# A change to a kernel

A Trainium2 kernel in raw Bass. Each change is traced through the code before it is run; then its result is given, and at the end why.

## The inputs

From the reference program:

~~~python
kernel_name = 'mk_conv_seq_d4_conv_nchw16_30ab2a'
~~~

The reference program's inputs, by name, type and shape:

~~~text
x: float32 [4, 16, 512, 512]
L0_conv_pos_w: float32 [16, 1, 3, 3]
L0_conv_pos_b: float32 [16]
L0_conv_alpha1: float32 [1, 1, 16]
L0_conv_beta1: float32 [1, 1, 16]
L0_conv_color1: float32 [16, 16]
L0_conv_qkv_w: float32 [48, 16]
L0_conv_qkv_b: float32 [48]
L0_conv_proj_w: float32 [16, 16]
L0_conv_proj_b: float32 [16]
L0_conv_alpha2: float32 [1, 1, 16]
L0_conv_beta2: float32 [1, 1, 16]
L0_conv_color2: float32 [16, 16]
L0_conv_fc1_w: float32 [64, 16]
L0_conv_fc1_b: float32 [64]
L0_conv_fc2_w: float32 [16, 64]
L0_conv_fc2_b: float32 [16]
L1_conv_alpha_param: float32 []
L1_conv_beta_param: float32 []
L2_conv_w1: float32 [16, 16, 3, 3]
L2_conv_b1: float32 [16]
L2_conv_w2: float32 [16, 16, 3, 3]
L2_conv_b2: float32 [16]
L3_conv_w1: float32 [16, 16, 3, 3]
L3_conv_b1: float32 [16]
L3_conv_w2: float32 [16, 16, 3, 3]
L3_conv_b2: float32 [16]
~~~

## The kernel

This version passes the check below. Parts that the changes do not touch are left out, as marked.

~~~python
from contextlib import ExitStack
import concourse.bass as bass
from concourse import mybir
F32 = mybir.dt.float32
F32R = mybir.dt.float32r
ALU = mybir.AluOpType
ACT = mybir.ActivationFunctionType
AX = mybir.AxisListType
STEPS = 10
def attention_stage(nc, x, dst, wt, DST_PAD=2):
    P = 128
    B, C, HP, WP = x.shape
    H, W = HP - 2, WP - 2
# ... lines 14 to 16 left out
    WR = P // C
# ... lines 18 to 25 left out
    with ExitStack() as ctx:
        def sb(n, shape):
            return ctx.enter_context(nc.sbuf_tensor("att_" + n, shape, F32))
        def sem(n):
            return ctx.enter_context(nc.semaphore("att_" + n))
        def psum(n, shape):
            return ctx.enter_context(nc.psum_tensor("att_" + n, shape, F32))
# ... lines 33 to 65 left out
        q_made, k_made, v_made = sem("q_made"), sem("k_made"), sem("v_made")
# ... lines 67 to 74 left out
        def wait(eng, s, value):
            if not isinstance(value, int) or value > 0:
                eng.wait_ge(s, value)
# ... lines 78 to 87 left out
        block = ctx.enter_context(nc.Block())
        @block.sync
        def _(sp):
# ... lines 91 to 118 left out
        def _(pe):
# ... lines 120 to 164 left out
            def fc1(i, par, j):
                if not there(i):
                    return
                bank = 1 - j % 2
# ... lines 169 to 199 left out
            def value(i, par):
# ... lines 201 to 234 left out
            def slot(i, par):
                o = 1 - par
                turn(i, 0, 0)
                scores(i, par, 2)
                turn(i, 0, 1)
                fc1(i - 1, o, 0)
                values(i, par, 0)
                fc1(i - 1, o, 1)
                turn(i, 1, 0)
                query(i + 1, o)
                scores(i, par, 3)
                turn(i, 1, 1)
                key(i + 1, o)
                values(i, par, 1)
                fc1(i - 1, o, 2)
                turn(i, 2, 0)
                scores(i + 1, o, 0)
                turn(i, 2, 1)
                fc1(i - 1, o, 3)
                values(i, par, 2)
                value(i + 1, o)
                turn(i, 3, 0)
                scores(i + 1, o, 1)
                turn(i, 3, 1)
                fc2(i - 2, par, (0,))
                values(i, par, 3)
                fc2(i - 2, par, (1, 2, 3))
                project(i)
            every_slot(pe, slot)
        @block.scalar
        def _(act):
            act.wait_ge(w_ready, 1)
            def move_t(i, rg, half):
# ... lines 268 to 270 left out
                if half == 0:
                    wait(act, pv_made, i * 4 + (rg - 1))
                ws = slice(half * (WC // 2), (half + 1) * (WC // 2))
                act.activation(pt[:, rg % 2, ws].rearrange("p w n -> p (w n)"), ps_t[:, :, :].rearrange("p w n -> p (w n)"),
                               ACT.Copy).then_inc(t_copied, 1)
# ... lines 276 to 281 left out
            def move_h(i, par, j):
# ... lines 283 to 285 left out
                if j == 0:
                    wait(act, f2_made, i - 1)
                act.activation(hid[:, par, j, :], ps_m[1 - j % 2][:, :], ACT.Copy).then_inc(h_copied, 1)
# ... lines 289 to 296 left out
            def split_k(i, par):
                if not there(i):
                    return
                act.wait_ge(k_made, i + 1)
# ... lines 301 to 314 left out
            def move_o(i):
# ... lines 316 to 318 left out
                act.activation(o_sb[:, :], ps_o[:, :], ACT.Identity, bias=b_qkv[:, 2:3]).then_inc(o_copied, 1)
            def gelu(i, par):
# ... lines 321 to 323 left out
                act.activation(hid[:, par].rearrange("p j t -> p (j t)"), hid[:, par].rearrange("p j t -> p (j t)"),
                               ACT.Gelu, bias=b_fc1[:, 0:1]).then_inc(gelu_done, 1)
            def to_rows(i, par):
                if not there(i):
                    return
                if par == 0:
                    wait(act, out_stored, i * (8 * WR))
                act.wait_ge(y_done, i + 1)
                act.activation(out_rows[:, :, par * CW:(par + 1) * CW].rearrange("p y (w x) -> p w y x", x=WS),
                               y_sb[:, :].rearrange("p (w y x) -> p w y x", y=WS, x=WS), ACT.Copy).then_inc(row_copied, 1)
            def slot(i, par):
                o = 1 - par
                move_t(i, 0, 0)
                exps(i, 1)
                move_t(i, 0, 1)
                move_h(i - 1, o, 0)
                move_h(i - 1, o, 1)
                to_rows(i - 3, o)
                exps(i, 2)
                move_t(i, 1, 0)
                split_q(i + 1, o)
                move_t(i, 1, 1)
                split_k(i + 1, o)
                move_h(i - 1, o, 2)
                exps(i, 3)
                move_t(i, 2, 0)
                move_t(i, 2, 1)
                move_h(i - 1, o, 3)
                split_v(i + 1, o)
                move_t(i, 3, 0)
                exps(i + 1, 0)
                move_t(i, 3, 1)
                move_o(i)
                gelu(i - 1, o)
                act.preload_act_table_set("exp_and_others")
            every_slot(act, slot)
        @block.gpsimd
        def _(pool):
            def norm(i, rg):
                if not there(i):
                    return
                pool.wait_ge(rec_done, i * 4 + (rg + 1))
                pool.tensor_tensor(pr[:, rg], pr[:, rg], rs[:, rg, :].unsqueeze(2).to_broadcast([P, WC * HEADS, N]),
                                   ALU.mult).then_inc(norm_done, 1)
            def slot(i, par):
                norm(i, 1)
                norm(i, 2)
                norm(i, 3)
                norm(i + 1, 0)
            every_slot(pool, slot)
        @block.vector
        def _(dve):
# ... lines 376 to 378 left out
            dve.tensor_scalar(fc1_al[:, :, :], fc1_raw[:, :, :], alpha2, None, ALU.mult).then_inc(setup, 1)
# ... lines 380 to 383 left out
            dve.tensor_tensor(b_qkv[:, :], ps_m[0][:, 0:3], b_qkv_in, ALU.add).then_inc(setup, 1)
            dve.wait_ge(setup, 3)
            dve.tensor_scalar(q_bias[:, :], q_scale, b_qkv[:, 0:1], None, ALU.mult)
            dve.tensor_scalar(k_bias[:, :], head_mask, b_qkv[:, 1:2], None, ALU.mult).then_inc(w_ready, 1)
            dve.wait_ge(w_ready, 1)
            def conv(i, par, steps):
                if not there(i):
                    return
                for st in steps:
                    dy, dx = TAPS[st] if st < len(TAPS) else (1, 1)
                    view = xin[:, par, dy:dy + WS, dx:dx + CW]
                    if st == 0:
                        wait(dve, conv_step, i * STEPS_OF_CONV)
                        dve.wait_ge(x_in[par], (i + (2 - par)) * (8 * WR))
                        dve.tensor_scalar(acc[:, :, :], view, pos_w[:, 4:5], pos_b, ALU.mult, ALU.add).then_inc(conv_step, 1)
                        continue
                    dve.wait_ge(conv_step, i * STEPS_OF_CONV + st)
                    if st < len(TAPS):
                        dve.scalar_tensor_tensor(out=acc[:, :, :], in0=view, scalar=pos_w[:, 3 * dy + dx:3 * dy + dx + 1],
                                                 in1=acc[:, :, :], op0=ALU.mult, op1=ALU.add).then_inc(conv_step, 1)
                    else:
                        wait(dve, x2_done, i - 1)
                        turned = [a.rearrange("p y (w x) -> p w y x", x=WS) for a in (acc[:, :, :], view)]
                        dve.tensor_tensor(xs[:, par, :].rearrange("p (w y x) -> p w y x", y=WS, x=WS), *turned,
                                          ALU.add).then_inc(conv_step, 1)
            def top(i, rg):
# ... lines 410 to 414 left out
                wait(dve, t_made, i * 8 + (rg * 2 - 6))
                dve.wait_ge(max_done, i * 4 + (rg + 1))
                dve.tensor_tensor(pr[:, rg], sc, mx[:, rg, :].unsqueeze(2).to_broadcast([P, WC * HEADS, N]),
                                  ALU.subtract).then_inc(sub_done, 1)
            def total(i, rg):
# ... lines 420 to 422 left out
                dve.tensor_reduce(sm[:, rg, :], pr[:, rg], AX.X, ALU.add).then_inc(sum_done, 1)
                dve.wait_ge(sum_done, i * 4 + (rg + 1))
                dve.reciprocal(rs[:, rg, :], sm[:, rg, :]).then_inc(rec_done, 1)
            def residual(i, par):
# ... lines 427 to 429 left out
                wait(dve, y_done, i - 1)
                dve.scalar_tensor_tensor(out=x2[:, par, :], in0=ps_m[1][:, :], scalar=b_proj, in1=xs[:, par, :],
                                         op0=ALU.add, op1=ALU.add).then_inc(x2_done, 1)
            def finish(i, par):
# ... lines 434 to 436 left out
                wait(dve, row_copied, i)
                dve.scalar_tensor_tensor(out=y_sb[:, :], in0=ps_m[0][:, :], scalar=b_fc2, in1=x2[:, par, :],
                                         op0=ALU.add, op1=ALU.add).then_inc(y_done, 1)
            def slot(i, par):
                o = 1 - par
                residual(i - 1, o)
                total(i, 1)
                conv(i + 1, o, range(9, 10))
                top(i, 2)
                conv(i + 2, par, range(0, 1))
                total(i, 2)
                top(i, 3)
                conv(i + 2, par, range(1, 3))
                total(i, 3)
                conv(i + 2, par, range(3, 5))
                top(i + 1, 0)
                conv(i + 2, par, range(5, 6))
                conv(i + 2, par, range(6, 7))
                total(i + 1, 0)
                top(i + 1, 1)
                conv(i + 2, par, range(7, 9))
                finish(i - 2, par)
            every_slot(dve, slot)
def attention_weights(a):
    import numpy as np
    C, WR, HID = 16, 8, 64
# ... lines 463 to 476 left out
    vec = np.concatenate(
        [np.tile(a["pos_w"].reshape(C, 9), (WR, 1)), tile(a["pos_b"]), tile(a["alpha1"]), tile(a["beta1"]), tile(a["alpha2"]),
         tile(a["beta2"])] + [tile(a["qkv_b"][C * k:C * k + C]) for k in range(3)] +
# ... lines 480 to 483 left out
    return dict(
        color=np.stack([blocks(a["color1"]), blocks(a["color2"])], axis=1),
        qkv=np.stack([blocks(np.ascontiguousarray(qkv[C * k:C * k + C].T)) for k in range(3)], axis=1),
# ... lines 487 to 491 left out
def surface_consts():
    import numpy as np
    P = 128
# ... lines 495 to 502 left out
    for taps, div, weights in profiles.values():
        r = len(taps) // 2
        band = np.zeros((P, P), np.float32)
        for m in range(P):
            for o, v in enumerate(taps):
# ... lines 508 to 512 left out
def surface_mask(slots, edge_slot, halo, blocks, block_rows):
    import numpy as np
    m = np.zeros((128, slots), np.float32)
    m[halo:128 - halo, :] = 0.01
    m[:, edge_slot] = 0.0
    for b in range(blocks):
        m[b * block_rows + halo:(b + 1) * block_rows - halo, edge_slot] = 0.01
    return m
def surface_stage(nc, x1, u10, mats, mask, alpha_in, beta_in, STEPS):
    P = 128
    IMAGES, HP, W = x1.shape
    HALO = 2
    OWN = P - 2 * HALO
    KT = (HP - 2 * HALO) // OWN
    REST = HP - 2 * HALO - KT * OWN
    BLOCK = REST + 2 * HALO
    GI = 8
    HI = GI // 2
    GROUPS = IMAGES // GI
    UNITS = HI * KT + 1
    FIRST = HI // 2
    REST_UNIT = FIRST * KT
# ... lines 535 to 540 stand in the diff
        "A": [(-2, 4), (0, 5), (2, 4)],
        "B": [(-2, 6), (-1, 7), (1, 8), (2, 9)],
        "C": [(-2, 10), (-1, 11), (0, 12), (1, 11), (2, 10)],
    }
    def unit0(j):
        return j * KT + (1 if j >= FIRST else 0)
    with ExitStack() as ctx:
        def sb(name, shape, dt=F32):
            return ctx.enter_context(nc.sbuf_tensor(name, shape, dt))
        def sem(name):
            return ctx.enter_context(nc.semaphore(name))
        u = sb("surf_u", [P, UNITS, 2, W])
        parts = sb("surf_parts", [P, 2, 2, 2, W + 4], F32R)
        matf = sb("surf_matf", [P, NM, P])
        matr = sb("surf_matr", [P, NM, P], F32R)
        dt_mask = sb("surf_dt", [P, UNITS])
# ... lines 557 to 566 stand in the diff
        made = {n: sem("made_" + n) for n in "pqABC"}
# ... lines 568 to 579 stand in the diff
            return flat(bufs[n][:, par])
        def bank(name, par):
            return banks[(5 * par + list(TAPS).index(name)) % 4]
        def last_in_bank(j, par):
            names = list(TAPS)
            if j == 4:
                return names[0], 0
            o = 1 - par
            return names[max(x for x in range(5) if (5 * o + x) % 4 == (5 * par + j) % 4)], 1
        block = ctx.enter_context(nc.Block())
        @block.sync
        def _(sp):
            sp.dma_start(matf[:, :, :], mats).then_inc(init_loaded, 16)
            sp.dma_start(dt_mask[:, :], mask).then_inc(init_loaded, 16)
            sp.dma_start(ab[:, 0:1], alpha_in.to_broadcast([P, 1])).then_inc(init_loaded, 16)
            sp.dma_start(ab[:, 1:2], beta_in.to_broadcast([P, 1])).then_inc(init_loaded, 16)
            sp.wait_ge(init_done, 1)
            def landed(c):
                sp.wait_ge(moved, c)
                sp.sem_inc(batches, 1)
            def load_pair(g, j):
                for t in range(2):
                    img = g * GI + (j + t * HI)
                    for k in range(KT):
                        sp.dma_start(u[:, unit0(j) + k, t, :],
                                     x1[bass.ds(img, 1), OWN * k:OWN * k + P, :].rearrange("a p w -> p (a w)")).then_inc(moved, 16)
            def load_rests(g):
                for t in range(2):
                    for j in range(HI):
                        img = g * GI + (j + t * HI)
                        sp.dma_start(u[j * BLOCK:(j + 1) * BLOCK, REST_UNIT, t, :],
                                     x1[bass.ds(img, 1), OWN * KT:OWN * KT + BLOCK, :].rearrange("a p w -> p (a w)")).then_inc(moved, 16)
            def store_pair(g, j):
                for t in range(2):
                    img = g * GI + (j + t * HI)
                    for k in range(KT):
                        sp.dma_start(u10[bass.ds(img, 1), HALO + OWN * k:HALO + OWN * (k + 1), :].rearrange("a p w -> p (a w)"),
                                     u[HALO:P - HALO, unit0(j) + k, t, :]).then_inc(moved, 16)
            def store_rests(g):
                for t in range(2):
                    for j in range(HI):
                        img = g * GI + (j + t * HI)
                        sp.dma_start(u10[bass.ds(img, 1), HALO + OWN * KT:HALO + OWN * KT + REST, :].rearrange("a p w -> p (a w)"),
# ... lines 623 to 645 left out
            sp.sem_inc(unit_ready, KT)
# ... lines 647 to 653 left out
            sp.sem_inc(unit_ready, UNITS - KT)
# ... lines 655 to 657 left out
            def exchange(done, before):
                c = before
                for j in range(FIRST):
                    sp.wait_ge(updated, done + unit0(j) + KT)
                    c = c + 16 * exchange_pair(j)
                    landed(c)
                sp.wait_ge(updated, done + REST_UNIT + 1)
# ... lines 665 to 668 left out
                sp.sem_inc(unit_ready, STEP_A - 1)
                for j in range(FIRST, HI):
                    sp.wait_ge(updated, done + unit0(j) + KT)
# ... lines 672 to 674 left out
                sp.sem_inc(unit_ready, UNITS - STEP_A + 1)
            def boundary(g, done, before, load):
                c = before
                for j in range(FIRST):
                    sp.wait_ge(updated, done + unit0(j) + KT)
# ... lines 680 to 689 left out
                sp.wait_ge(updated, done + REST_UNIT + 1)
# ... lines 691 to 695 left out
                if load:
# ... lines 697 to 699 left out
                    sp.sem_inc(unit_ready, STEP_A)
                for j in range(FIRST, HI):
                    sp.wait_ge(updated, done + unit0(j) + KT)
# ... lines 703 to 712 left out
                if load:
                    sp.sem_inc(unit_ready, UNITS - STEP_A)
            BD = 16 * (2 * (loads_pair * HI + rests) + 2 * HI)
            GROUP_MOVES = (STEPS - 1) * EX + BD
            if GROUPS > 1:
                with sp.Fori(0, GROUPS - 1) as g:
                    with sp.Fori(0, STEPS - 1) as s:
                        exchange(g * (STEPS * UNITS) + s * UNITS, g * GROUP_MOVES + s * EX + n0)
                    boundary(g, g * (STEPS * UNITS) + (STEPS - 1) * UNITS, g * GROUP_MOVES + ((STEPS - 1) * EX + n0), True)
            last = GROUPS - 1
            with sp.Fori(0, STEPS - 1) as s:
                exchange(s * UNITS + last * STEPS * UNITS, s * EX + (last * GROUP_MOVES + n0))
            boundary(last, last * STEPS * UNITS + (STEPS - 1) * UNITS, last * GROUP_MOVES + (STEPS - 1) * EX + n0, False)
        @block.tensor
        def _(pe):
            pe.wait_ge(mats_round, 1)
            def unit(n, par, first):
                pe.wait_ge(lo_done, n + 1)
                for j, (name, taps) in enumerate(TAPS.items()):
                    ps = bank(name, par)
                    if not first or j == 4:
                        before, back = last_in_bank(j, par)
                        pe.wait_ge((clipped if before == "p" else copied)[before], n - back + 1)
                    count = 2 * len(taps)
                    for t in range(2):
                        i = 0
                        for off, mat in taps:
                            for part in range(2):
                                mm = pe.matmul(ps[:, t, :], matr[:, mat, :], parts[:, par, part, t, off + 2:off + 2 + W],
                                               start=(i == 0), stop=(i == count - 1))
                                i += 1
                    mm.then_inc(made[name], 1)
            unit(0, 0, True)
            unit(1, 1, False)
            with pe.Fori(2, TOTAL, 2) as n:
                unit(n, 0, False)
                unit(n + 1, 1, False)
# ... lines 750 to 811 stand in the diff
            dve.memset(u[:, REST_UNIT].rearrange("p t w -> p (t w)"), 0.0).then_inc(init_set, 1)
            dve.wait_ge(init_set, 2)
            dve.sem_inc(init_done, 1)
            dve.wait_ge(init_loaded, 64)
            dve.tensor_copy(matr[:, :, :], matf[:, :, :]).then_inc(mats_round, 1)
            dve.scalar_tensor_tensor(out=absab[:, :], in0=ab[:, :], scalar=-1.0, in1=ab[:, :], op0=ALU.mult, op1=ALU.max).then_inc(init_set, 1)
            dve.wait_ge(init_set, 3)
            CLIP = (10.0, -10.0, ALU.min, ALU.max)
            def low(n, o):
# ... lines 821 to 914 stand in the diff
    B, C, HP, W = src.shape
    PAD = 2
    H = HP - 2 * PAD
    M = C * ROUT
    NB = 4
    TILES = -(-H // ROUT)
    LOOPS = (TILES - 1) // NB
    with ExitStack() as ctx:
        def sb(n, shape):
            return ctx.enter_context(nc.sbuf_tensor(f"{name}_{n}", shape, F32))
        def sem(n):
            return ctx.enter_context(nc.semaphore(f"{name}_{n}"))
        w_sb = sb("w", [P, 3, M])
        b_sb = sb("b", [M, 1])
        rows = sb("rows", [P, NB, B, W + 2])
        outs = sb("outs", [M, NB, B, W])
        res = sb("res", [M, NB, B, W]) if residual is not None else None
        us = sb("us", [P, NB, B, W]) if mix_with is not None else None
        xs = sb("xs", [P, NB, B, W]) if mix_with is not None else None
        ps = [ctx.enter_context(nc.psum_tensor(f"{name}_ps{i}", [M, B, W], F32)) for i in range(2)]
        w_loaded, padded = sem("w_loaded"), sem("padded")
        loaded = [sem(f"loaded{b}") for b in range(NB)]
        stored = [sem(f"stored{b}") for b in range(NB)]
        scaled, mix_done, conv_done, out_done = sem("scaled"), sem("mix_done"), sem("conv_done"), sem("out_done")
        if mixed is not None:
            y_stored = [sem(f"y_stored{b}") for b in range(NB)]
        def wait(eng, s, value):
            if not isinstance(value, int) or value > 0:
                eng.wait_ge(s, value)
        def every_tile(eng, body):
            for b in range(NB):
                body(0, b, ROUT * b)
            if LOOPS > 1:
                with eng.Fori(1, LOOPS) as i:
# ... lines 949 to 952 left out
        def dram_rows(a, b, row, n):
            return a[b, :, bass.ds(row, n), :]
        block = ctx.enter_context(nc.Block())
        @block.sync
        def _(sp):
            sp.dma_start(w_sb[:, :, :], weights).then_inc(w_loaded, 16)
            sp.dma_start(b_sb[:, :], bias).then_inc(w_loaded, 16)
            sp.wait_ge(padded, 1)
            def body(i, b, row):
                t = i * NB + b
                if mix_with is None:
                    wait(sp, conv_done, t - NB + 1)
                    for bb in range(B):
                        sp.dma_start(rows[:, b, bb, 1:W + 1], dram_rows(src, bb, row + PAD - 1, RIN)).then_inc(loaded[b], 16)
                else:
                    wait(sp, mix_done, t - NB + 1)
                    for bb in range(B):
                        sp.dma_start(us[:, b, bb, :], dram_rows(src, bb, row + PAD - 1, RIN)).then_inc(loaded[b], 16)
                        sp.dma_start(xs[:, b, bb, :], dram_rows(mix_with, bb, row + PAD - 1, RIN)).then_inc(loaded[b], 16)
                if residual is not None:
                    wait(sp, out_done, t - NB + 1)
                    for bb in range(B):
                        sp.dma_start(res[:, b, bb, :], dram_rows(residual, bb, row + PAD, ROUT)).then_inc(loaded[b], 16)
            every_tile(sp, body)
        NLOAD = 16 * B * (1 + (mix_with is not None) + (residual is not None))
        @block.tensor
        def _(pe):
            pe.wait_ge(w_loaded, 32)
            def body(i, b, row):
                t = i * NB + b
                if mix_with is None:
                    pe.wait_ge(loaded[b], (i + 1) * NLOAD)
                else:
                    pe.wait_ge(mix_done, t + 1)
                wait(pe, out_done, t - 1)
                for bb in range(B):
                    for dx in range(3):
                        mm = pe.matmul(ps[b % 2][:, bb, :], w_sb[:, dx, :], rows[:, b, bb, dx:dx + W],
                                       start=(dx == 0), stop=(dx == 2))
                mm.then_inc(conv_done, 1)
            every_tile(pe, body)
        @block.vector
        def _(dve):
            dve.memset(rows[:, :, :, 0:W + 2:W + 1].rearrange("p n b w -> p (n b) w"), 0.0).then_inc(padded, 1)
# ... lines 997 to 1000 left out
            def mix_body(i, b, row):
                t = i * NB + b
                dve.wait_ge(loaded[b], (i + 1) * NLOAD)
                dve.tensor_scalar(xs[:, b], xs[:, b], 0.3, None, ALU.mult).then_inc(scaled, 1)
                wait(dve, y_stored[b], i * (16 * B))
                wait(dve, conv_done, t - NB + 1)
                dve.wait_ge(scaled, t + 1)
                dve.scalar_tensor_tensor(out=rows[:, b, :, 1:W + 1], in0=us[:, b], scalar=0.7, in1=xs[:, b],
                                         op0=ALU.mult, op1=ALU.add).then_inc(mix_done, 1)
            def sum_body(i, b, row):
# ... lines 1011 to 1013 left out
                wait(dve, stored[b], i * (16 * B))
                dve.scalar_tensor_tensor(out=outs[:, b], in0=ps[b % 2][:, :, :], scalar=b_sb[:, 0:1], in1=res[:, b],
                                         op0=ALU.add, op1=ALU.add).then_inc(out_done, 1)
# ... lines 1017 to 1021 left out
        def _(act):
            act.wait_ge(w_loaded, 32)
            def body(i, b, row):
                t = i * NB + b
                if relu:
                    act.wait_ge(conv_done, t + 1)
                    wait(act, stored[b], i * (16 * B))
                    act.activation(outs[:, b].rearrange("p b w -> p (b w)"), ps[b % 2][:, :, :].rearrange("p b w -> p (b w)"),
                                   ACT.Relu, bias=b_sb[:, 0:1]).then_inc(out_done, 1)
                act.wait_ge(out_done, t + 1)
                if isinstance(i, int) and t == TILES - 1:
                    act.wait_ge(stored[(t - 1) % NB], ((t - 1) // NB + 1) * (16 * B))
                for bb in range(B):
                    act.dma_start(dram_rows(dst, bb, row + dst_pad, ROUT), outs[:, b, bb, :]).then_inc(stored[b], 16)
            every_tile(act, body)
            for b in range(NB):
                act.wait_ge(stored[b], ((TILES - 1 - b) // NB + 1) * (16 * B))
        if mixed is not None:
            @block.gpsimd
            def _(pool):
                def body(i, b, row):
                    t = i * NB + b
                    pool.wait_ge(mix_done, t + 1)
                    if not isinstance(i, int) or t > 0:
                        pool.wait_ge(y_stored[(b - 1) % NB], (i + 1 if b else i) * (16 * B))
                    for bb in range(B):
                        pool.dma_start(dram_rows(mixed, bb, row + PAD - 1, RIN), rows[:, b, bb, 1:W + 1]).then_inc(y_stored[b], 16)
                every_tile(pool, body)
                for b in range(NB):
                    pool.wait_ge(y_stored[b], ((TILES - 1 - b) // NB + 1) * (16 * B))
# ... lines 1052 to 1062 left out
def clear_halos(nc, zeros, arrays):
    with nc.semaphore("halos_cleared") as cleared, nc.semaphore("zeroed") as zeroed, \
            nc.sbuf_tensor("zero_rows", [64, zeros], F32) as rows, nc.Block() as block:
        @block.vector
        def _(dve):
            dve.memset(rows[:, :], 0.0).then_inc(zeroed, 1)
        @block.sync
        def _(sp):
            sp.wait_ge(zeroed, 1)
            for a in arrays:
                h = a.shape[2]
                images = a.rearrange("b c h w -> (b c) h w")
                for r in (0, h - 2):
                    sp.dma_start(images[:, r:r + 2, :].rearrange("i r w -> i (r w)"), rows[:, :]).then_inc(cleared, 16)
            sp.wait_ge(cleared, 16 * 2 * len(arrays))
def build(nc, ins, out):
    B, C, H, W = out.shape
# ... lines 1080 to 1091 left out
def kernel(**inputs):
# ... lines 1093 to 1096 left out
    H = given["x"].shape[2]
# ... lines 1098 to 1119 left out
~~~

## The check

Each version is built for the chip and then run in the instruction-level simulator with its race detector on. The run must end, and the outputs must be finite and agree with the reference within bounds. A version can fail by a data race, a semaphore race, a deadlock, NaN or inf, wrong values, a read of memory that it has not written, or a refusal by the build. The simulator fills memory that was never written with NaN and refuses most reads of bytes that still belong to an earlier tile.

## Change 1, to the kernel above

~~~diff
--- before.py
+++ after.py
@@ -535,6 +535,7 @@
     TOTAL = GROUPS * STEPS * UNITS
     NM = mats.shape[1]
     EPS = 1e-6
+    DT = 0.01
     TAPS = {
         "p": [(-1, 0), (1, 1)],
         "q": [(-1, 2), (0, 3), (1, 2)],
@@ -557,10 +558,12 @@
         ab = sb("surf_ab", [P, 2])
         absab = sb("surf_absab", [P, 2])
         clip_h = sb("surf_clip_h", [P, 2])
+        minus_dt = sb("surf_minus_dt", [P, UNITS])
+        dt_ab = sb("surf_dt_ab", [P, 2])
+        minus_alpha, beta = dt_ab[:, 0:1], dt_ab[:, 1:2]
         bufs = {n: sb("surf_" + n, [P, 2, 2, W]) for n in
-                ("pc", "qc", "Ac", "Bc", "Cc", "p2", "q2", "B2", "g", "rK", "rH", "nK", "m")}
+                ("pc", "qc", "Ac", "Bc", "Cc", "p2", "q2", "B2", "ds", "rK", "rH", "nK", "m")}
         banks = [ctx.enter_context(nc.psum_tensor(f"surf_ps{i}", [P, 2, W], F32)) for i in range(4)]
-        alpha, beta = absab[:, 0:1], absab[:, 1:2]
         init_loaded, init_set, init_done, mats_round = (sem(n) for n in ("init_loaded", "init_set", "init_done", "mats_round"))
         batches, moved, unit_ready, updated = sem("batches"), sem("moved"), sem("unit_ready"), sem("updated")
         hi_done, lo_done = sem("hi_done"), sem("lo_done")
@@ -568,12 +571,19 @@
         copied = {n: sem("copied_" + n) for n in "qABC"}
         clipped = {n: sem("clipped_" + n) for n in "pqABC"}
         squared = {n: sem("squared_" + n) for n in "pqB"}
-        g_sum, ac_done, numk, pq_done, t12_done, numh = (sem(n) for n in ("g_sum", "ac_done", "numk", "pq_done", "t12_done", "numh"))
+        g_sum, ac_done, numk, pq_done, t12_done, numh, u_added = (
+            sem(n) for n in ("g_sum", "ac_done", "numk", "pq_done", "t12_done", "numh", "u_added"))
         den_squared, den_ln, g_ln, g_pow, pow_ln, rk_done, rh_done = (
             sem(n) for n in ("den_squared", "den_ln", "g_ln", "g_pow", "pow_ln", "rk_done", "rh_done"))
+        sums_begun = sem("sums_begun")
         t1_done, t2_done, m_done = sem("t1_done"), sem("t2_done"), sem("m_done")
-        k_made, k_clipped, h_scaled, h_clipped, s_done, s_clipped, u_stepped = (
-            sem(n) for n in ("k_made", "k_clipped", "h_scaled", "h_clipped", "s_done", "s_clipped", "u_stepped"))
+        k_made, k_clipped, h_scaled, h_clipped, s_done, s_clipped = (
+            sem(n) for n in ("k_made", "k_clipped", "h_scaled", "h_clipped", "s_done", "s_clipped"))
+        def here(unit):
+            return not isinstance(unit, int) or 0 <= unit < TOTAL
+        def wait(eng, s, value):
+            if not isinstance(value, int) or value > 0:
+                eng.wait_ge(s, value)
         def flat(ap):
             return ap.rearrange("p t w -> p (t w)")
         def buf(n, par):
@@ -750,62 +760,97 @@
         @block.scalar
         def _(act):
             act.preload_act_table_set("natural_log_exp_and_others")
-            def slot(n, par, new=True, mid=True, nxt=True, wait_ready=True):
+            def slot(n, par):
                 o = 1 - par
-                if mid:
-                    act.wait_ge(made["C"], n)
-                    if not isinstance(n, int) or n > 2:
-                        act.wait_ge(s_done, n - 2)
-                    act.activation(buf("Cc", o), flat(bank("C", o)[:, :, :]), ACT.Copy).then_inc(copied["C"], 1)
-                    act.wait_ge(clipped["B"], n)
-                    act.activation(buf("B2", o), buf("Bc", o), ACT.Square).then_inc(squared["B"], 1)
-                if nxt:
+                if here(n + 1):
+                    act.wait_ge(unit_ready, n + 2)
+                if here(n):
+                    wait(act, pq_done, n - 1)
+                    act.wait_ge(made["q"], n + 1)
+                    act.activation(buf("qc", par), flat(bank("q", par)[:, :, :]), ACT.Copy).then_inc(copied["q"], 1)
+                if here(n + 1):
                     act.activation(parts[:, o, 0, :, 2:W + 2], u[:, bass.ds((n + 1) % UNITS, 1), :, :].rearrange("p a t w -> p (a t) w"),
                                    ACT.Copy).then_inc(hi_done, 1)
-                if mid:
-                    act.wait_ge(g_sum, n)
-                    act.activation(buf("rK", o), buf("g", o), ACT.Square, bias=1.0).then_inc(den_squared, 1)
-                    act.activation(buf("rH", o), buf("g", o), ACT.Ln, bias=1.0 + EPS).then_inc(g_ln, 1)
-                if new:
-                    act.wait_ge(made["q"], n + 1)
-                    act.activation(buf("qc", par), flat(bank("q", par)[:, :, :]), ACT.Copy).then_inc(copied["q"], 1)
-                if mid:
+                if here(n):
+                    wait(act, h_scaled, n - 1)
+                    act.wait_ge(made["A"], n + 1)
+                    act.activation(buf("Ac", par), flat(bank("A", par)[:, :, :]), ACT.Copy).then_inc(copied["A"], 1)
+                    act.wait_ge(clipped["p"], n + 1)
+                    act.activation(buf("p2", par), buf("pc", par), ACT.Square).then_inc(squared["p"], 1)
+                    act.wait_ge(made["B"], n + 1)
+                    act.activation(buf("Bc", par), flat(bank("B", par)[:, :, :]), ACT.Copy).then_inc(copied["B"], 1)
+                    act.wait_ge(made["C"], n + 1)
+                    act.activation(buf("Cc", par), flat(bank("C", par)[:, :, :]), ACT.Copy).then_inc(copied["C"], 1)
+                if here(n - 1):
+                    act.wait_ge(g_sum, n * 16)
+                    act.activation(buf("rK", o), buf("p2", o), ACT.Square, bias=1.0).then_inc(den_squared, 1)
+                    wait(act, s_done, n - 2)
+                    act.activation(buf("rH", o), buf("p2", o), ACT.Ln, bias=1.0 + EPS).then_inc(g_ln, 1)
                     act.wait_ge(den_squared, n)
                     act.activation(buf("rK", o), buf("rK", o), ACT.Ln, bias=EPS).then_inc(den_ln, 1)
+                if here(n):
+                    act.wait_ge(clipped["q"], n + 1)
+                    act.activation(buf("q2", par), buf("qc", par), ACT.Square).then_inc(squared["q"], 1)
+                if here(n - 1):
                     act.wait_ge(g_ln, n)
                     act.activation(buf("rH", o), buf("rH", o), ACT.Exp, scale=1.5).then_inc(g_pow, 1)
-                if new:
-                    act.wait_ge(clipped["p"], n + 1)
-                    act.activation(buf("p2", par), buf("pc", par), ACT.Square).then_inc(squared["p"], 1)
-                    act.wait_ge(made["A"], n + 1)
-                    act.activation(buf("Ac", par), flat(bank("A", par)[:, :, :]), ACT.Copy).then_inc(copied["A"], 1)
-                if mid:
                     act.wait_ge(den_ln, n)
                     act.activation(buf("rK", o), buf("rK", o), ACT.Exp, scale=-1.0).then_inc(rk_done, 1)
                     act.wait_ge(g_pow, n)
                     act.activation(buf("rH", o), buf("rH", o), ACT.Ln, bias=EPS, scale=2.0).then_inc(pow_ln, 1)
-                if new:
-                    if wait_ready:
-                        act.wait_ge(unit_ready, n + 3)
-                    act.wait_ge(made["B"], n + 1)
-                    act.activation(buf("Bc", par), flat(bank("B", par)[:, :, :]), ACT.Copy).then_inc(copied["B"], 1)
-                    act.wait_ge(clipped["q"], n + 1)
-                    act.activation(buf("q2", par), buf("qc", par), ACT.Square).then_inc(squared["q"], 1)
-                if mid:
+                if here(n):
+                    wait(act, k_made, n - 1)
+                    act.wait_ge(clipped["B"], n + 1)
+                    act.activation(buf("B2", par), buf("Bc", par), ACT.Square).then_inc(squared["B"], 1)
+                if here(n - 1):
                     act.wait_ge(pow_ln, n)
                     act.activation(buf("rH", o), buf("rH", o), ACT.Exp, scale=-1.0).then_inc(rh_done, 1)
             act.wait_ge(unit_ready, 2)
             act.activation(parts[:, 0, 0, :, 2:W + 2], u[:, 0, :, :], ACT.Copy).then_inc(hi_done, 1)
-            slot(0, 0, mid=False)
-            slot(1, 1)
-            slot(2, 0)
-            slot(3, 1)
+            for n in range(4):
+                slot(n, n % 2)
             with act.Fori(4, TOTAL - 2, 2) as n:
                 slot(n, 0)
                 slot(n + 1, 1)
-            slot(TOTAL - 2, 0, wait_ready=False)
-            slot(TOTAL - 1, 1, nxt=False, wait_ready=False)
-            slot(TOTAL, 0, new=False, nxt=False)
+            for n in range(TOTAL - 2, TOTAL + 1):
+                slot(n, n % 2)
+        @block.gpsimd
+        def _(pool):
+            def slot(n, par):
+                o = 1 - par
+                if here(n - 1):
+                    pool.wait_ge(ac_done, n)
+                    pool.wait_ge(squared["B"], n)
+                    wait(pool, numk, (n - 1) * 16)
+                    pool.sem_inc(sums_begun, 1)
+                    pool.dma_start(buf("nK", o), buf("B2", o), accum_op=ALU.add).then_inc(numk, 16)
+                    pool.wait_ge(t12_done, n * 16)
+                    pool.wait_ge(m_done, n)
+                    wait(pool, numh, (n - 1) * 16)
+                    pool.sem_inc(sums_begun, 1)
+                    pool.dma_start(buf("Cc", o), buf("m", o), accum_op=ALU.add).then_inc(numh, 16)
+                if here(n):
+                    pool.wait_ge(t2_done, n + 1)
+                    pool.wait_ge(squared["q"], n + 1)
+                    wait(pool, g_sum, n * 16)
+                    pool.sem_inc(sums_begun, 1)
+                    pool.dma_start(buf("p2", par), buf("q2", par), accum_op=ALU.add).then_inc(g_sum, 16)
+                    pool.wait_ge(t1_done, n + 1)
+                    pool.sem_inc(sums_begun, 1)
+                    pool.dma_start(buf("Cc", par), buf("Ac", par), accum_op=ALU.add).then_inc(t12_done, 16)
+                if here(n - 2):
+                    pool.wait_ge(s_clipped, n - 1)
+                    wait(pool, u_added, (n - 2) * 16)
+                    pool.sem_inc(sums_begun, 1)
+                    pool.dma_start(u[:, bass.ds((n - 2) % UNITS, 1), :, :].rearrange("p a t w -> p (a t w)"), buf("ds", par),
+                                   accum_op=ALU.add).then_inc(u_added, 16)
+            for n in range(4):
+                slot(n, n % 2)
+            with pool.Fori(4, TOTAL - 2, 2) as n:
+                slot(n, 0)
+                slot(n + 1, 1)
+            for n in range(TOTAL - 2, TOTAL + 2):
+                slot(n, n % 2)
         @block.vector
         def _(dve):
             dve.memset(parts[:, :, :, :, :].rearrange("p a b t w -> p (a b t w)").bitcast(F32), 0.0).then_inc(init_set, 1)
@@ -821,94 +866,87 @@
                 dve.wait_ge(hi_done, n + 1)
                 dve.tensor_tensor(parts[:, o, 1, :, 2:W + 2], u[:, bass.ds(n % UNITS, 1), :, :].rearrange("p a t w -> p (a t) w"),
                                   parts[:, o, 0, :, 2:W + 2].bitcast(F32), ALU.subtract).then_inc(lo_done, 1)
-            def slot(n, par, new=True, mid=True, end=True, nxt=True):
+            def slot(n, par):
                 o = 1 - par
-                if end:
-                    dve.wait_ge(rk_done, n - 1)
-                    dve.wait_ge(numk, n - 1)
-                    dve.tensor_tensor(buf("nK", par), buf("nK", par), buf("rK", par), ALU.mult).then_inc(k_made, 1)
-                if new:
+                if here(n):
                     dve.wait_ge(made["p"], n + 1)
                     dve.tensor_scalar(buf("pc", par), flat(bank("p", par)[:, :, :]), *CLIP).then_inc(clipped["p"], 1)
-                if nxt:
-                    low(n + 1, o)
-                if mid:
-                    dve.wait_ge(squared["q"], n)
-                    dve.tensor_tensor(buf("g", o), buf("p2", o), buf("q2", o), ALU.add).then_inc(g_sum, 1)
-                    dve.wait_ge(clipped["C"], n)
-                    dve.tensor_tensor(buf("nK", o), buf("Ac", o), buf("Cc", o), ALU.mult).then_inc(ac_done, 1)
-                    dve.scalar_tensor_tensor(out=buf("p2", o), in0=buf("p2", o), scalar=1.0, in1=buf("Cc", o),
-                                             op0=ALU.add, op1=ALU.mult).then_inc(t2_done, 1)
-                if end:
+                if here(n - 2):
                     dve.wait_ge(rh_done, n - 1)
-                    dve.wait_ge(numh, n - 1)
-                    dve.scalar_tensor_tensor(out=buf("Cc", par), in0=buf("Cc", par), scalar=beta, in1=buf("rH", par),
+                    dve.wait_ge(numh, (n - 1) * 16)
+                    dve.scalar_tensor_tensor(out=buf("rH", par), in0=buf("Cc", par), scalar=beta, in1=buf("rH", par),
                                              op0=ALU.mult, op1=ALU.mult).then_inc(h_scaled, 1)
                     dve.wait_ge(k_made, n - 1)
                     dve.tensor_scalar(buf("nK", par), buf("nK", par), 5.0, -5.0, ALU.min, ALU.max).then_inc(k_clipped, 1)
-                if mid:
-                    dve.scalar_tensor_tensor(out=buf("q2", o), in0=buf("q2", o), scalar=1.0, in1=buf("Ac", o),
-                                             op0=ALU.add, op1=ALU.mult).then_inc(t1_done, 1)
-                    dve.scalar_tensor_tensor(out=buf("m", o), in0=buf("pc", o), scalar=-2.0, in1=buf("qc", o),
-                                             op0=ALU.mult, op1=ALU.mult).then_inc(pq_done, 1)
-                    dve.wait_ge(ac_done, n)
-                    dve.wait_ge(squared["B"], n)
-                    dve.tensor_tensor(buf("nK", o), buf("nK", o), buf("B2", o), ALU.subtract).then_inc(numk, 1)
-                if end:
+                if here(n + 1):
+                    low(n + 1, o)
+                if here(n - 2):
                     dve.wait_ge(h_scaled, n - 1)
-                    dve.tensor_scalar(buf("Cc", par), buf("Cc", par), clip_h[:, 0:1], clip_h[:, 1:2], ALU.min, ALU.max).then_inc(h_clipped, 1)
-                if new:
+                    dve.tensor_scalar(buf("rH", par), buf("rH", par), clip_h[:, 0:1], clip_h[:, 1:2], ALU.min, ALU.max).then_inc(h_clipped, 1)
+                if here(n):
+                    dve.wait_ge(copied["A"], n + 1)
+                    dve.tensor_scalar(buf("Ac", par), buf("Ac", par), *CLIP).then_inc(clipped["A"], 1)
+                if here(n - 1):
+                    dve.wait_ge(pq_done, n)
+                    dve.wait_ge(clipped["B"], n)
+                    dve.tensor_tensor(buf("m", o), buf("m", o), buf("Bc", o), ALU.mult).then_inc(m_done, 1)
+                if here(n):
                     dve.wait_ge(copied["q"], n + 1)
                     dve.tensor_scalar(buf("qc", par), buf("qc", par), *CLIP).then_inc(clipped["q"], 1)
-                if mid:
-                    dve.wait_ge(pq_done, n)
-                    dve.tensor_tensor(buf("m", o), buf("m", o), buf("Bc", o), ALU.mult).then_inc(m_done, 1)
-                    dve.wait_ge(t1_done, n)
-                    dve.wait_ge(t2_done, n)
-                    dve.tensor_tensor(buf("p2", o), buf("q2", o), buf("p2", o), ALU.add).then_inc(t12_done, 1)
-                if end:
+                    dve.wait_ge(copied["B"], n + 1)
+                    dve.tensor_scalar(buf("Bc", par), buf("Bc", par), *CLIP).then_inc(clipped["B"], 1)
+                if here(n - 4):
+                    dve.wait_ge(u_added, (n - 3) * 16)
+                    uv = u[:, bass.ds((n - 4) % UNITS, 1), :, :].rearrange("p a t w -> p (a t) w")
+                    dve.tensor_scalar(uv[:, :, 0:W:W - 1], uv[:, :, 1:W - 1:W - 3], 1.0, None, ALU.mult).then_inc(updated, 1)
+                if here(n):
+                    dve.wait_ge(copied["C"], n + 1)
+                    dve.tensor_scalar(buf("Cc", par), buf("Cc", par), *CLIP).then_inc(clipped["C"], 1)
+                if here(n - 2):
                     dve.wait_ge(h_clipped, n - 1)
                     dve.wait_ge(k_clipped, n - 1)
-                    dve.scalar_tensor_tensor(out=buf("nK", par), in0=buf("nK", par), scalar=alpha, in1=buf("Cc", par),
+                    dve.scalar_tensor_tensor(out=buf("ds", par), in0=buf("nK", par), scalar=minus_alpha, in1=buf("rH", par),
                                              op0=ALU.mult, op1=ALU.add).then_inc(s_done, 1)
-                if new:
-                    dve.wait_ge(copied["A"], n + 1)
-                    dve.tensor_scalar(buf("Ac", par), buf("Ac", par), *CLIP).then_inc(clipped["A"], 1)
-                if mid:
-                    dve.wait_ge(t12_done, n)
-                    dve.wait_ge(m_done, n)
-                    dve.tensor_tensor(buf("Cc", o), buf("p2", o), buf("m", o), ALU.add).then_inc(numh, 1)
-                if end:
+                if here(n):
+                    dve.wait_ge(clipped["q"], n + 1)
+                    dve.scalar_tensor_tensor(out=buf("m", par), in0=buf("pc", par), scalar=-2.0, in1=buf("qc", par),
+                                             op0=ALU.mult, op1=ALU.mult).then_inc(pq_done, 1)
+                    dve.wait_ge(clipped["A"], n + 1)
+                    dve.wait_ge(clipped["C"], n + 1)
+                    wait(dve, s_done, n - 1)
+                    dve.scalar_tensor_tensor(out=buf("nK", par), in0=buf("Ac", par), scalar=-1.0, in1=buf("Cc", par),
+                                             op0=ALU.mult, op1=ALU.mult).then_inc(ac_done, 1)
+                if here(n - 2):
                     dve.wait_ge(s_done, n - 1)
-                    dve.tensor_scalar(buf("nK", par), buf("nK", par), 1.0, -1.0, ALU.min, ALU.max).then_inc(s_clipped, 1)
-                if new:
-                    dve.wait_ge(copied["B"], n + 1)
-                    dve.tensor_scalar(buf("Bc", par), buf("Bc", par), *CLIP).then_inc(clipped["B"], 1)
-                if end:
-                    dve.wait_ge(s_clipped, n - 1)
-                    un = u[:, bass.ds((n - 2) % UNITS, 1), :, :].rearrange("p a t w -> p (a t w)")
-                    dve.scalar_tensor_tensor(out=un, in0=buf("nK", par), scalar=dt_mask[:, bass.ds((n - 2) % UNITS, 1)], in1=un,
-                                             op0=ALU.mult, op1=ALU.add).then_inc(u_stepped, 1)
-                if new:
-                    dve.wait_ge(copied["C"], n + 1)
-                    dve.tensor_scalar(buf("Cc", par), buf("Cc", par), *CLIP).then_inc(clipped["C"], 1)
-                if end:
-                    uv = u[:, bass.ds((n - 2) % UNITS, 1), :, :].rearrange("p a t w -> p (a t) w")
-                    dve.wait_ge(u_stepped, n - 1)
-                    dve.tensor_scalar(uv[:, :, 0:W:W - 1], uv[:, :, 1:W - 1:W - 3], 1.0, None, ALU.mult).then_inc(updated, 1)
+                    k = bass.ds((n - 2) % UNITS, 1)
+                    dve.tensor_scalar(buf("ds", par), buf("ds", par), dt_mask[:, k], minus_dt[:, k], ALU.min, ALU.max).then_inc(s_clipped, 1)
+                if here(n):
+                    dve.wait_ge(squared["p"], n + 1)
+                    dve.wait_ge(ac_done, n + 1)
+                    dve.scalar_tensor_tensor(out=buf("Cc", par), in0=buf("p2", par), scalar=1.0, in1=buf("Cc", par),
+                                             op0=ALU.add, op1=ALU.mult).then_inc(t2_done, 1)
+                    dve.wait_ge(squared["q"], n + 1)
+                    dve.scalar_tensor_tensor(out=buf("Ac", par), in0=buf("q2", par), scalar=1.0, in1=buf("Ac", par),
+                                             op0=ALU.add, op1=ALU.mult).then_inc(t1_done, 1)
+                if here(n - 1):
+                    dve.wait_ge(rk_done, n)
+                    dve.wait_ge(numk, n * 16)
+                    dve.tensor_tensor(buf("nK", o), buf("nK", o), buf("rK", o), ALU.mult).then_inc(k_made, 1)
+            for i, v in enumerate((-DT, DT)):
+                dve.tensor_scalar(dt_ab[:, i:i + 1], absab[:, i:i + 1], v, None, ALU.mult).then_inc(init_set, 1)
+            dve.tensor_scalar(minus_dt[:, :], dt_mask[:, :], -1.0, None, ALU.mult).then_inc(init_set, 1)
+            dve.wait_ge(init_set, 6)
             for i, v in enumerate((5.0, -5.0)):
                 dve.tensor_scalar(clip_h[:, i:i + 1], beta, v, None, ALU.mult).then_inc(init_set, 1)
-            dve.wait_ge(init_set, 5)
+            dve.wait_ge(init_set, 8)
             low(0, 0)
-            slot(0, 0, mid=False, end=False)
-            slot(1, 1, end=False)
-            with dve.Fori(2, TOTAL - 2, 2) as n:
+            for n in range(4):
+                slot(n, n % 2)
+            with dve.Fori(4, TOTAL - 2, 2) as n:
                 slot(n, 0)
                 slot(n + 1, 1)
-            slot(TOTAL - 2, 0)
-            slot(TOTAL - 1, 1, nxt=False)
-            slot(TOTAL, 0, new=False, nxt=False)
-            slot(TOTAL + 1, 1, new=False, mid=False, nxt=False)
+            for n in range(TOTAL - 2, TOTAL + 4):
+                slot(n, n % 2)
 RIN, ROUT = 8, 6
 def conv_stage(nc, name, src, dst, weights, bias, relu, residual=None, mix_with=None, mixed=None, dst_pad=0):
     P = 128
~~~

### Trace

1. The diff, hunk by hunk.
- Hunk 1: adds `DT = 0.01`.
- Hunk 2: adds `minus_dt`, `dt_ab` and the views `minus_alpha`, `beta`; buffer "g" becomes "ds"; the `alpha, beta` views of `absab` go.
- Hunk 3: adds semaphores `u_added`, `sums_begun`; drops `u_stepped`; adds `here`, `wait`.
- Hunk 4: reorders the ScalarE slot, moving the copies out of banks q, A, B, C and into `parts`; adds a GpSimd block of five accumulating DMAs into `nK`, `Cc`, `p2`, `Cc`, `u`, on `numk`, `numh`, `g_sum`, `t12_done`, `u_added`.
- Hunk 5: reorders the VectorE slot; folds DT into `dt_ab`; `init_set` now counts to 8; `updated` for unit n-4 comes in slot n.

2. Operands. The Trainium skill, "DMA: Bandwidth & Descriptors", allows accumulation on GpSimd DMAs only and requires a wait on the earlier DMA's semaphore before any other access of the same bytes. All five come from `pool`, are SBUF to SBUF, fp32, and increment by 16. `dt_mask[:, k], minus_dt[:, k]` are two fp32 pointer scalars of one dtype. Whether the builder takes two register-offset scalars is not printed. Growth is under 100 bytes a partition.

3. Setup and arithmetic. `init_set`: 2 memsets, `absab` gives 3, `dt_ab` two writes 5, `minus_dt` 6 (`wait_ge(init_set, 6)`), `clip_h` 8. `dt_mask` is loaded under `init_loaded, 64`. With a=|alpha|, b=|beta|:
- `nK` = -A·C + B², times `rK`, clipped to ±5, is -clip(K). Times `minus_alpha` = -DT·a it gives DT·a·clip(K).
- `Cc` = (1+p²)C + (1+q²)A + m, with m = -2pqB. Times DT·b·`rH`, clipped to ±5·DT·b.
- `ds` is clipped to ±`dt_mask`, which is 0.01 or 0. That equals the old clip(s, ±1)·mask.
- `p2` += `q2` yields g, after `t2_done` has read the plain p².
The values agree up to rounding.

4. Writer of `parts[:, o, 0]` against TensorE. ScalarE slot n copies unit n+1 over the half that the matmuls of unit n-1 read. The copy follows `act.wait_ge(made["q"], n + 1)`, and slot n-1 already held `act.wait_ge(made["C"], n + 1)`, value n, the last matmul of unit n-1. `low(n + 1, o)` waits `hi_done` n+2, behind the same wait. `unit_ready` n+2 covers unit n+1; the largest value asked is TOTAL, in slot TOTAL-2. Closed.

5. PSUM banks. par 0: p0 q1 A2 B3 C0; par 1: p1 q2 A3 B0 C1. Each bank has one reader, VectorE for p and ScalarE otherwise, and the unchanged `last_in_bank` waits still name `clipped["p"]` or `copied`, each incremented once a unit. ScalarE reads C after `made["C"]`, which follows `clipped["p"]` of the same unit, so the two readers of that bank never overlap.

6. Does a DMA semaphore see two transfers in flight? `numk`, `numh`, `g_sum`, `u_added` each wait for their previous count before issue. `t12_done` has no such wait beside its DMA. In slot n the earlier line `pool.wait_ge(t12_done, n * 16)` covers units 0..n-1 (n=1: 16; n=4: 64), so unit n is alone. Every waiter asks for (unit+1)·16: `g_sum` n·16 for unit n-1, `numh` (n-1)·16 for unit n-2, `u_added` (n-3)·16 for unit n-4. Can a count pass a waited value early? `g_sum` of unit n waits on `squared["q"]` n+1, raised after ScalarE's wait in slot n. `numk` of unit n needs `ac_done` n+1... raised in VectorE slot n, before its wait `numk` n·16 at the end of that slot; it also needs `squared["B"]`. The count may then climb past n·16, yet the DMA was issued only after `wait(pool, numk, ...)` saw that exact value, so the earlier transfer has landed either way. `sums_begun` is never waited on.

7. Reuse of each buffer by unit n after unit n-2.
- `qc`: `wait(act, pq_done, n - 1)` covers the m read. Its Square raised `squared["q"]` n-1, which GpSimd needed for `g_sum`, waited in ScalarE slot n-1.
- `Ac`, `Cc`: `wait(act, h_scaled, n - 1)` follows `numh` (n-1)·16, which follows `t12_done` and `t1_done`.
- `Bc`: that `numh` DMA followed `m_done` n-1; `B2` Square is covered through `numk` and `k_made`, issued before `h_scaled` and waited below.
- `p2`: its readers in ScalarE slot n-1 are closed by `den_squared` and `g_ln` waits there.
- `q2`: `g_sum` (n-1)·16 and `t1_done` both precede.
- `B2`: `wait(act, k_made, n - 1)` follows `numk`.
- `pc`: VectorE waited `squared["p"]` n-1 in slot n-2 and `pq_done` n-1 in slot n-1.
- `m`: `numh` (n-1)·16 is waited earlier in the same VectorE slot.
- `nK`: `wait(dve, s_done, n - 1)`.
- `rH` of unit n-1: `wait(act, s_done, n - 2)` covers unit n-3.
- `rK` of unit n-1 against `k_made` of unit n-3: ScalarE slot n-1 waited `k_made` n-2. For n=3 that is 1, unit 0 being only needed at n=3: covered.
- `ds` of unit n-2 against the DMA of unit n-4: `dve.wait_ge(u_added, (n - 3) * 16)` stands earlier in the slot.
The Square of `Bc` in unit n-2 precedes `numh` on GpSimd through `pool.wait_ge(squared["B"], n)`, which settles `Bc` more directly than the list said.

8. Same-engine reads on VectorE. `m` times `Bc` now has `clipped["B"]` n. `t1` overwrites `Ac` after `ac_done` n+1. `t2` reads `Cc` after `clipped["C"]`. The accumulate into `u` of unit n-2 follows `s_clipped`, hence the matmuls, `lo_done` and `hi_done`, the two readers of that unit. The column copy follows `u_added`, and the SyncE exchange follows `updated`.

9. Deadlock in the slots? VectorE slot n needs `rh_done` n-1 and `rk_done` n. `rk_done` n comes in ScalarE slot n after `g_sum` n·16, `s_done` n-1-1 (VectorE slot n-1) and `clipped["q"]` n+1, all earlier. ScalarE's `h_scaled` n-1 comes second in VectorE slot n and needs only GpSimd slot n-1. `numk` n·16 is first in GpSimd slot n, behind `s_clipped` n-2 of VectorE slot n-1. No cycle. Tails: GpSimd ends at TOTAL+1, VectorE at TOTAL+3, with `updated` = TOTAL.

10. Deadlock through SyncE? `updated` now lags: unit n-4 in slot n, after `low(n + 1, o)`, which needs `unit_ready` n+2. So `updated` = v needs `unit_ready` ≥ v+5. In `exchange`, the first release waits `updated` done+REST_UNIT+1 and the second done+UNITS. The second needs `unit_ready` done+UNITS+5, while done+UNITS+STEP_A-1 is in hand, given the initial UNITS. That holds for STEP_A ≥ 6. The first needs UNITS ≥ REST_UNIT+6, that is 2·KT ≥ 5. STEP_A and the value of KT are not printed. The old code needed about v+4, since slot v+1 on ScalarE waited `unit_ready` n+3 before `copied["B"]`, so the margin shrinks by one.

11. Weighing. No printed access is unordered and the arithmetic matches. The open points are the unprinted STEP_A margin and the builder's acceptance of the dynamic accumulating DMA. The riskiest new access is the accumulate into `u` reading `ds`, closed by `pool.wait_ge(s_clipped, n - 1)` and `dve.wait_ge(u_added, (n - 3) * 16)`. The version should pass.

Verdict before the run: it passes the check (chance of passing: 72 in 100).

### Result

The version passed the check. It also gave the right result on a Trainium2 chip.

## Why change 1 passed

A near version failed with a data race:

~~~text
RaceCondition: Single-core race (core 0)
WRITE(surf_nK) without proper synchronization with prior op READ(surf_nK) which is DVE instruction #7221, but this WRITE is only synchronized with DVE instructions through #7220.
[cut]
~~~

From that version to this one:

~~~diff
--- before.py
+++ after.py
@@ -909,12 +909,19 @@
                                              op0=ALU.mult, op1=ALU.add).then_inc(s_done, 1)
                 if here(n):
-                    dve.wait_ge(clipped["A"], n + 1)
-                    dve.wait_ge(clipped["C"], n + 1)
-                    dve.scalar_tensor_tensor(out=buf("nK", par), in0=buf("Ac", par), scalar=-1.0, in1=buf("Cc", par),
-                                             op0=ALU.mult, op1=ALU.mult).then_inc(ac_done, 1)
                     dve.wait_ge(clipped["q"], n + 1)
                     dve.scalar_tensor_tensor(out=buf("m", par), in0=buf("pc", par), scalar=-2.0, in1=buf("qc", par),
                                              op0=ALU.mult, op1=ALU.mult).then_inc(pq_done, 1)
+                    dve.wait_ge(clipped["A"], n + 1)
+                    dve.wait_ge(clipped["C"], n + 1)
+                    wait(dve, s_done, n - 1)
+                    dve.scalar_tensor_tensor(out=buf("nK", par), in0=buf("Ac", par), scalar=-1.0, in1=buf("Cc", par),
+                                             op0=ALU.mult, op1=ALU.mult).then_inc(ac_done, 1)
+                if here(n - 2):
+                    dve.wait_ge(s_done, n - 1)
+                    k = bass.ds((n - 2) % UNITS, 1)
+                    dve.tensor_scalar(buf("ds", par), buf("ds", par), dt_mask[:, k], minus_dt[:, k], ALU.min, ALU.max).then_inc(s_clipped, 1)
+                if here(n):
                     dve.wait_ge(squared["p"], n + 1)
+                    dve.wait_ge(ac_done, n + 1)
                     dve.scalar_tensor_tensor(out=buf("Cc", par), in0=buf("p2", par), scalar=1.0, in1=buf("Cc", par),
                                              op0=ALU.add, op1=ALU.mult).then_inc(t2_done, 1)
@@ -922,8 +929,4 @@
                     dve.scalar_tensor_tensor(out=buf("Ac", par), in0=buf("q2", par), scalar=1.0, in1=buf("Ac", par),
                                              op0=ALU.add, op1=ALU.mult).then_inc(t1_done, 1)
-                if here(n - 2):
-                    dve.wait_ge(s_done, n - 1)
-                    k = bass.ds((n - 2) % UNITS, 1)
-                    dve.tensor_scalar(buf("ds", par), buf("ds", par), dt_mask[:, k], minus_dt[:, k], ALU.min, ALU.max).then_inc(s_clipped, 1)
                 if here(n - 1):
                     dve.wait_ge(rk_done, n)
~~~

The tightest place is the reuse of `nK`. In VectorE slot n, the step for unit n-2 reads it as `in0=buf("nK", par)` while making `ds`, and raises `s_done`. Unit n has the same `par`, and its `out=buf("nK", par), in0=buf("Ac", par)` overwrites those bytes later in the same slot. The line `wait(dve, s_done, n - 1)` orders them: `s_done` counts one per unit, so n-1 covers units 0 to n-2 (n=2 waits for 1).

In the near version that write came directly after the `s_done` step, behind waits on `clipped["A"]` and `clipped["C"]` only. The message reports a WRITE of `surf_nK` unsynchronized with a READ by DVE instruction #7221, which the printed code fixes as the `s_done` step: the earlier VectorE reads of that `nK` are closed by the waits on `k_made` and `k_clipped` at n-1. The rule comes from the message: program order on VectorE does not order a write behind an earlier read; here the wait on `s_done` does.

The same hunk adds `dve.wait_ge(ac_done, n + 1)`, which protects `Cc` and `Ac` from overwrite while the `nK` step reads them; no run of a version lacking only that line is shown. The Trainium skill, "VectorE: DVE Perf Modes", measures stale data for a same-engine read after a write; it does not say whether a write after a read does harm on the chip.

The trace in hindsight. Step 7 decided it by naming `wait(dve, s_done, n - 1)` for `nK`; step 8 noted `ac_done` n+1. Step 11 ranked the accumulate into `u` riskiest, while the near version broke at `nK`.

Step 10 agrees with the printed lines: `sp.sem_inc(unit_ready, KT)` and `sp.sem_inc(unit_ready, UNITS - KT)` add up to the initial UNITS, and the bounds STEP_A ≥ 6 and 2·KT ≥ 5 follow from the printed waits; whether they are met rested on the unprinted STEP_A and the unprinted value of KT. Step 9 is false in "needs only GpSimd slot n-1": the `h_scaled` step also stands behind `dve.wait_ge(rh_done, n - 1)` and `dve.wait_ge(made["p"], n + 1)`, neither of which closes a cycle. Step 5 is false as written in "Each bank has one reader": banks 0 and 1 are read by VectorE for p and by ScalarE otherwise, and it is each product that has one reader. Step 2's "under 100 bytes" rests on the unprinted value of UNITS.

The result settles both open doubts: no deadlock through `unit_ready`, and the builder accepts the accumulating DMA into `u` and both register-offset scalars.

To carry over. When a reordered VectorE slot in raw Bass makes unit n write a parity buffer that unit n-2 reads earlier in the same slot, check that a wait that covers that reader, here `s_done` at n-1, or an explicit drain stands before the write, since the race check does not accept program order.
